# A change to a kernel

A Trainium2 kernel in raw Bass. Each change is traced through the code before it is run; then its result is given, and at the end why.

## The inputs

From the reference program:

~~~python
kernel_name = 'mk_decoder_postln_d4_seqx_r8_480f0d'
~~~

The reference program's inputs, by name, type and shape:

~~~text
x: float32 [8, 256, 256]
ctx_2048: float32 [8, 64, 256]
mask_BxS2_bk0: bool [8, 64]
L0_attn_W_qkv: float32 [768, 256]
L0_attn_b_qkv: float32 [768]
L0_attn_W_out: float32 [256, 256]
L0_attn_b_out: float32 [256]
L0_xattn_Wq: float32 [256, 256]
L0_xattn_bq: float32 [256]
L0_xattn_Wkv: float32 [256, 512]
L0_xattn_bkv: float32 [512]
L0_xattn_Wp: float32 [256, 256]
L0_xattn_bp: float32 [256]
L0_ffn_w1: float32 [704, 256]
L0_ffn_w2: float32 [704, 256]
L0_ffn_w3: float32 [256, 704]
L1_attn_w_qkv: float32 [5120, 256]
L1_attn_w_o: float32 [256, 2048]
L1_attn_q_norm_w: float32 [128]
L1_attn_q_norm_b: float32 [128]
L1_attn_k_norm_w: float32 [128]
L1_attn_k_norm_b: float32 [128]
L1_xattn_wq: float32 [256, 256]
L1_xattn_bq: float32 [256]
L1_xattn_wkv: float32 [512, 256]
L1_xattn_bkv: float32 [512]
L1_xattn_wp: float32 [256, 256]
L1_xattn_bp: float32 [256]
L1_ffn_w1: float32 [1024, 256]
L1_ffn_g1: float32 [256]
L1_ffn_w2: float32 [1024, 256]
L1_ffn_g2: float32 [256]
L1_ffn_w3: float32 [256, 1024]
L1_ffn_g3: float32 [1024]
L2_attn_Wq: float32 [256, 256]
L2_attn_Wk: float32 [256, 256]
L2_attn_Wv: float32 [256, 256]
L2_attn_Wo: float32 [256, 256]
L2_attn_rms_w: float32 [256]
L2_xattn_Wq: float32 [256, 256]
L2_xattn_Wg: float32 [256, 256]
L2_xattn_bg: float32 [256]
L2_xattn_Wkv: float32 [512, 256]
L2_xattn_Wo: float32 [256, 256]
L2_ffn_gate_w: float32 [1024, 256]
L2_ffn_gate_b: float32 [1024]
L2_ffn_val_w: float32 [1024, 256]
L2_ffn_val_b: float32 [1024]
L2_ffn_out_w: float32 [256, 1024]
L2_ffn_out_b: float32 [256]
L3_attn_Wq: float32 [256, 4096]
L3_attn_Wk: float32 [256, 512]
L3_attn_Wv: float32 [256, 512]
L3_attn_Wo: float32 [4096, 256]
L3_attn_q_norm_w: float32 [128]
L3_attn_k_norm_w: float32 [128]
L3_ffn_w_gate: float32 [1024, 256]
L3_ffn_w_up: float32 [1024, 256]
L3_ffn_w_down: float32 [256, 1024]
~~~

## The kernel

This version passes the check below. Parts that the changes do not touch are left out, as marked.

~~~python
from contextlib import ExitStack
import numpy as np
import concourse.bass as bass
from concourse import mybir
P = 128
SEQS = 8
TOK = 256
TT = TOK // P
DM = 256
KC = DM // P
CTX = 64
HEADS = 16
# ... lines 13 to 28 left out
ACT = mybir.ActivationFunctionType
AX = mybir.AxisListType
BLOBS = [
    ("L0A", [("w", (KC, 3 * DM)), ("wo", (KC, DM)), ("bqk", (2 * KC,)), ("bv", (DM,)), ("bo", (DM,)), ("par", (2,))]),
    ("L0X", [("wq", (KC, DM)), ("wk", (KC, DM)), ("wv", (KC, DM)), ("wp", (KC, DM)), ("bq", (DM,)), ("bk", (DM,)),
             ("bv", (KC,)), ("bp", (DM,))]),
    ("L0F", [("w1", (KC, F704)), ("w2", (KC, F704)), ("w3", (6, DM))]),
    ("L1A", [("wq", (KC, 2048)), ("wg", (KC, 2048)), ("wk", (KC, 512)), ("wv", (KC, 512)), ("wo", (16, DM)),
             ("gb", (4, WIDE)), ("gbs", (4, WIDE)), ("cs", (TT, 2, WIDE))]),
    ("L1X", [("wq", (KC, DM)), ("wp", (KC, DM)), ("wk", (KC, DM)), ("wv", (KC, DM)),
             ("bq", (KC,)), ("bk", (KC,)), ("bv", (DM,)), ("bp", (DM,)), ("hm", (HEADS // KC,)), ("um", (2,))]),
    ("L1F", [("w1", (KC, F1024)), ("w2", (KC, F1024)), ("w3", (8, DM)), ("g1", (DM,)), ("g2", (DM,)), ("g3", (F1024,))]),
    ("L2A", [("wqk", (KC, 512)), ("wv", (KC, DM)), ("wo", (PCH, DM)), ("rms", (PCH,)), ("cs", (TT, 2, DM)),
             ("qd", (HEADS,)), ("kd", (HEADS,)), ("dm", (HEADS, P)), ("hb", (P,))]),
    ("L2X", [("wq", (KC, DM)), ("wg", (KC, DM)), ("wk", (KC, DM)), ("wv", (KC, DM)), ("wo", (KC, DM)), ("bg", (DM,)),
             ("bd", (136,))]),
    ("L2F", [("w1", (KC, F1024)), ("w2", (KC, F1024)), ("w3", (8, DM)), ("b1", (F1024,)), ("b2", (F1024,)), ("b3", (DM,)),
             ("bm", (4,))]),
    ("L3A", [("wq", (KC, 4096)), ("wk", (KC, 512)), ("wv", (KC, 512)), ("wo", (32, DM)), ("gb", (4, WIDE)),
             ("gbs", (4, WIDE)), ("cs", (TT, 2, WIDE))]),
    ("L3X", [("cr", (SEQS, DM))]),
    ("L3F", [("w1", (KC, F1024)), ("w2", (KC, F1024)), ("w3", (8, DM)), ("h128", (P,))]),
]
CONSTS = [("ident", (P,)), ("causal", (P,)), ("cT", (KC, SEQS, CTX))]
def columns(shape):
    return int(np.prod(shape))
def width(entries):
    return sum(columns(s) for _, s in entries)
class Views(dict):
    def __init__(self, tile, entries):
        at = 0
        for name, shape in entries:
            n = columns(shape)
            ap = tile[:, at:at + n]
            if len(shape) == 2:
                ap = ap.rearrange("p (a b) -> p a b", a=shape[0])
            if len(shape) == 3:
                ap = ap.rearrange("p (a b c) -> p a b c", a=shape[0], b=shape[1])
            self[name] = ap
            at += n
class Counted:
    def __init__(self, eng, own):
        self.eng, self.own, self.count = eng, own, {}
    def __call__(self, ins, sem=None, free=False):
        sem = self.own if sem is None else sem
        ins.then_inc(sem, 1)
        self.count[id(sem)] = self.count.get(id(sem), 0) + 1
        if not free:
            self.eng.wait_ge(sem, self.count[id(sem)])
class Core:
    def __init__(self, nc, ctx):
        self.nc, self.ctx = nc, ctx
        big = max(width(e) for n, (_, e) in enumerate(BLOBS) if n % 2)
        small = max(width(e) for n, (_, e) in enumerate(BLOBS) if n % 2 == 0)
        self.region = [self.sb("weights_a", [P, small]), self.sb("weights_b", [P, big])]
        self.X = self.sb("X", [P, (SEQS + 2) * TT, DM])
        self.const = self.sb("const", [P, width(CONSTS)])
        self.k = Views(self.const, CONSTS)
        self.idb = self.sb("idb", [P, P], BF16)
        self.idh = self.sb("idh", [P, P], F16)
        self.causal = self.sb("causal_bf", [P, P], BF16)
        self.ones = self.sb("ones", [P, P])
        self.mhalf = self.sb("mhalf", [P, 16])
        self.eps = self.sb("eps", [P, 1])
        self.magic = self.sb("magic", [P, 1])
        self.mask = self.sb("mask", [P, SEQS * CTX // 4], U32)
        self.Xc = self.sb("Xc", [P, TT, DM])
        self.XT = self.sb("XT", [P, KC, TOK])
        self.R = self.sb("R", [P, TT, DM])
        self.On = self.sb("On", [P, TT, DM])
        self.oT = self.sb("oT", [P, KC, TOK])
        self.st = self.sb("st", [P, TT, 6])
        self.mv = self.sb("mv", [P, TT, 2])
        self.ve = self.sb("ve", [P, TT])
        self.rs = self.sb("rs", [P, TT])
        self.ps = ctx.enter_context(nc.psum_tensor("ps", [P, 8, 512], F32))
        self.loaded = [ctx.enter_context(nc.semaphore(f"loaded_{name}")) for name, _ in BLOBS]
    def sb(self, name, shape, dt=F32):
        return self.ctx.enter_context(self.nc.sbuf_tensor("s_" + name, shape, dt))
    def bank(self, n, dt=F32):
# ... lines 109 to 114 stand in the diff
        self.sems = []
        self.tag = BLOBS[n][0]
        self.w = Views(core.region[n % 2], BLOBS[n][1])
        self.loaded = core.loaded[n]
        (self.x_copied, self.xT_made, self.xT_ready, self.y_made, self.var_ready, self.rstd_ready,
         self.vec_step, self.on_ready, self.oT_made, self.oT_ready, self.y_read) = self.sem(
            "x_copied", "xT_made", "xT_ready", "y_made", "var_ready", "rstd_ready", "vec_step", "on_ready", "oT_made",
            "oT_ready", "y_read")
    def __enter__(self):
        return self
    def __exit__(self, *a):
        self.ctx.close()
    def sb(self, name, shape, dt=F32):
        return self.ctx.enter_context(self.nc.sbuf_tensor(f"{self.tag}_{name}", shape, dt))
    def sem(self, *names):
        new = [self.ctx.enter_context(self.nc.semaphore(f"{self.tag}_{name}")) for name in names]
        self.sems += new
        return new
    def clear(self):
        with self.nc.Block() as block:
            @block.gpsimd
            def _(pool):
                numbers = sorted(s.num for s in self.sems)
                first = numbers[0]
                for n, after in zip(numbers, numbers[1:] + [None]):
                    if after != n + 1:
                        pool.sem_clear(range(first, n + 1))
                        first = after
    def vec_take_x(self, v, i):
        c = self.core
        v(v.eng.tensor_copy(c.Xc[:], c.X[:, bass.ds((i + 1) * TT, TT), :]), self.x_copied)
    def pe_turn_x(self, pe, bank=0, t=0):
        c = self.core
        pe.wait_ge(self.x_copied, t + 1)
        xt = c.bank(bank).rearrange("p (k t) -> p k t", k=KC)
        for k in range(KC):
            for j in range(TT):
                last = pe.transpose(xt[:, k, j * P:(j + 1) * P], c.Xc[:, j, k * P:(k + 1) * P], c.k["ident"])
        last.then_inc(self.xT_made, 1)
    def pe_turn_rows(self, pe, bank=0, t=0):
        c = self.core
        if t:
            pe.wait_ge(self.xT_ready, t)
        xt = c.bank(bank).rearrange("p (k t) -> p k t", k=KC)
        for k in range(KC):
            for j in range(TT):
                last = pe.transpose(xt[:, k, j * P:(j + 1) * P], c.X[:, (t + 1) * TT + j, k * P:(k + 1) * P], c.k["ident"])
        last.then_inc(self.xT_made, 1)
    def act_xT(self, a, bank=0, t=0):
        c = self.core
        a.wait_ge(self.xT_made, t + 1)
        a.copy(c.XT[:], c.bank(bank).rearrange("p (k t) -> p k t", k=KC)).then_inc(self.xT_ready, 1)
    def pe_project_rows(self, pe, w, turn_bank=2, bank=1):
        pe.wait_ge(self.on_ready, TT)
        self.pe_turn_on(pe, turn_bank)
        self.pe_project_on(pe, w, bank)
    def pe_turn_on(self, pe, turn_bank=2):
        c = self.core
        o = c.bank(turn_bank).rearrange("p (k t) -> p k t", k=KC)
        for k in range(KC):
            for j in range(TT):
                last = pe.transpose(o[:, k, j * P:(j + 1) * P], c.On[:, j, k * P:(k + 1) * P], c.k["ident"])
        last.then_inc(self.oT_made, 1)
    def pe_project_on(self, pe, w, bank=1, t=0, tiles=range(TT)):
        c = self.core
        pe.wait_ge(self.oT_ready, t + 1)
        for j in tiles:
            last = project(pe, c.bank(bank)[:, j * DM:(j + 1) * DM], lambda k: c.oT[:, k, j * P:(j + 1) * P],
                           lambda k: w[:, k, :])
        if j == TT - 1:
            last.then_inc(self.y_made, 1)
    def act_oT(self, a, turn_bank=2, t=0):
        c = self.core
        a.wait_ge(self.oT_made, t + 1)
        a.copy(c.oT[:], c.bank(turn_bank).rearrange("p (k t) -> p k t", k=KC)).then_inc(self.oT_ready, 1)
    def vec_norm(self, v, i, bank, bias=None, apart=False):
        c = self.core
        e = v.eng
        e.wait_ge(self.y_made, 1)
        y = c.ps[:, bank:bank + TT, 0:DM] if apart else c.bank(bank).rearrange("p (j d) -> p j d", j=TT)
# ... lines 195 to 220 left out
    def vec_add_y(self, v, at, bank, bias, t=0):
# ... lines 222 to 257 left out
def over(ap, n):
    return ap.rearrange("p (o d) -> p o d", o=1).broadcast_to([ap.shape[0], n, ap.shape[1]])
def spread(ap, n):
    return ap.rearrange("p (h o) -> p h o", o=1).broadcast_to([ap.shape[0], ap.shape[1], n])
# ... lines 262 to 265 left out
def causal_scores(pe, c, bank, q, k, K=slice(0, P)):
    for j in range(TT):
# ... lines 268 to 270 left out
        last = pe.matmul(out[:, j * P:(j + 1) * P], c.idb[:], c.causal[:], start=False, stop=True)
# ... lines 272 to 276 left out
def sublayer_l0_attn(core, n, prefetch):
# ... lines 278 to 296 left out
    with Sublayer(core, n) as S:
# ... lines 298 to 387 left out
        with nc.Block() as block:
# ... lines 389 to 392 left out
            def _(pe):
                def scores(p):
# ... lines 395 to 405 left out
                    for x in range(2):
                        for j in range(TT):
                            last = pe.matmul(c.bank(2 * (p % 2) + x)[:, 2 * j * P:(2 * j + 1) * P], c.idb[:], c.causal[:], start=False,
# ... lines 409 to 525 left out
def sublayer_l0_cross(core, n, prefetch):
# ... lines 527 to 555 left out
    with Sublayer(core, n) as S:
# ... lines 557 to 587 left out
        def turn_rows(pe, bank, j):
            for ch in range(QCH):
                last = pe.transpose(c.bank(bank, BF16)[:, ch * P:(ch + 1) * P], rq[:, j, ch * P:(ch + 1) * P], c.idb[:])
# ... lines 591 to 919 left out
def sublayer_l0_ffn(core, n, prefetch):
# ... lines 921 to 924 left out
    with Sublayer(core, n) as S:
# ... lines 926 to 935 left out
        mean_pe, mean_act, mean_vec = mean_abs(S, parts, F704 * DM, tot, mean, flat(hT[:, 0])[:, 0:parts[2].shape[1]])
# ... lines 937 to 1073 left out
class TernaryWeights(Sublayer):
    def __init__(self, core, n, kind, scratch=None, junk=2):
        self.core, self.nc = core, core.nc
# ... lines 1077 to 1081 left out
        self.norms, self.biases = kind == "L1F", kind == "L2F"
# ... lines 1083 to 1093 left out
        if self.norms:
# ... lines 1095 to 1101 left out
    def pe_sums(self, pe, bank=0):
# ... lines 1103 to 1123 left out
    def act_magic(self, a, m):
        a.wait_ge(self.inv_ready, 1)
        if m == 2 and self.norms:
            a.wait_ge(self.last_sums_ready, 2)
        if self.norms:
# ... lines 1129 to 1142 left out
    def vec_sum(self, v):
        v.eng.wait_ge(self.loaded, 16)
        v(v.eng.tensor_reduce(self.tot[:, 0:1], self.parts[0], AX.X, ALU.add, apply_absolute_value=True), self.sums_ready, free=True)
        if not self.norms:
            v(v.eng.memset(self.nmagic[:], -MAGIC), free=True)
    def vec_scales(self, v):
# ... lines 1149 to 1151 left out
        if self.norms:
# ... lines 1153 to 1166 left out
    def vec_round(self, v, m, step):
        e, part = v.eng, self.parts[m]
        out = flat(self.Wb[m][:, 0:KC] if m < 2 else self.Wb[m][:])
        if self.norms:
# ... lines 1171 to 1186 left out
def sublayer_ternary_ffn(core, n, prefetch, kind, T=None):
# ... lines 1188 to 1190 left out
    norms, biases, hadamard = kind == "L1F", kind == "L2F", kind == "L3F"
    levels = 128.0 if hadamard else 127.0
    least = {"L1F": 1e-4, "L2F": 1e-5, "L3F": 1e-5}[kind]
    XQ = 2 if norms else 1
# ... lines 1195 to 1200 left out
    with Sublayer(core, n) as S:
# ... lines 1202 to 1206 left out
        if norms:
# ... lines 1208 to 1215 left out
        rq = S.sb("rq", [P, NT, 3]) if norms else rc
# ... lines 1217 to 1220 left out
        if norms:
# ... lines 1222 to 1227 left out
        if hadamard:
# ... lines 1229 to 1237 left out
        if norms:
            xsum_ready, xmean_ready, xrr_ready, hsum_ready, hmean_ready, hrr_ready = S.sem(
                "xsum_ready", "xmean_ready", "xrr_ready", "hsum_ready", "hmean_ready", "hrr_ready")
        if biases:
            xi_zeroed, rp_step, rp_ready, xb_ready, xb_used = S.sem(
                "xi_zeroed", "rp_step", "rp_ready", "xb_ready", "xb_used")
        if hadamard:
            u_ready, u_turned, uT_ready, had_made = S.sem("u_ready", "u_turned", "uT_ready", "had_made")
        hq_turned = S.sem("hq_turned_0", "hq_turned_1")
        def row(t):
            return c.X[:, TT + t, :]
        with nc.Block() as block:
            @block.sync
            def _(sp):
                prefetch(sp)
                for t in range(NT):
                    sp.wait_ge(hround_ready, t + 1)
                    if t >= 2:
                        sp.wait_ge(hiT_ready, t - 1)
                    sp.dma_start_transpose(out=hqT[:, t % 2, :].rearrange("p (c q) -> p c q", q=P), in_=hq[:, t % 2, :]).then_inc(
                        hq_turned[t % 2], 16)
                    if last_stage and t >= 7 and t % 2:
                        sp.wait_ge(rows_done, t - 5)
                        store(c, sp, (t - 7) // 2)
                if last_stage:
                    for i in range(SEQS - 3, SEQS):
                        sp.wait_ge(rows_done, TT * (i + 1))
                        store(c, sp, i)
            @block.tensor
            def _(pe):
                def turn_inputs(t):
                    pe.wait_ge(xi_ready, t + 1)
                    if biases:
                        pe.wait_ge(rp_ready, t + 1)
                    if t:
                        pe.wait_ge(xiT_ready, t)
                    o = c.bank(0, BF16)[:, 0:XQ * KX * P].rearrange("p (q k t) -> p q k t", q=XQ, k=KX)
                    for q in range(XQ):
                        for k in range(KX):
                            last = pe.transpose(o[:, q, k, :], xi[:, t % 2, q, k * P:(k + 1) * P], c.idb[:])
                    last.then_inc(xi_turned, 1)
                def gates(t, hf):
                    pe.wait_ge(xiT_ready, t + 1)
                    g = t * NH + hf
                    if g == 0:
                        pe.wait_ge(T.w_ready, 2)
                        if biases:
                            pe.wait_ge(T.brow_ready, 2)
                    if g >= 2:
                        pe.wait_ge(gu_used, g - 1)
                    for u in range(2):
                        last = project(pe, c.bank(1 + 2 * (g % 2) + u), lambda k: xiT[:, t % 2, u if norms else 0, k, :],
                                       lambda k: Wb[u][:, k, hf * 512:(hf + 1) * 512], KX)
                    last.then_inc(gu_made, 1)
                def turn_hidden(t):
                    pe.wait_ge(u_ready, t + 1)
                    if t:
                        pe.wait_ge(hround_ready, t)
                    for ch in range(FCH):
                        last = pe.transpose(c.bank(5 + ch // 4)[:, (ch % 4) * P:(ch % 4 + 1) * P],
                                            hb[:, t % 2, ch * P:(ch + 1) * P], c.k["ident"])
                        if ch % 4 == 3:
                            last.then_inc(u_turned, 1)
                def transform(t):
                    for ch in range(FCH):
                        if ch % 4 == 0:
                            pe.wait_ge(uT_ready, 2 * t + ch // 4 + 1)
                        last = pe.matmul(c.bank(5 + ch // 4)[:, (ch % 4) * P:(ch % 4 + 1) * P], uT[:, ch, :], w["h128"],
                                         start=True, stop=True)
                    last.then_inc(had_made, 1)
                def down(t):
                    pe.wait_ge(hiT_ready, t + 1)
                    if t:
                        pe.wait_ge(S.var_ready, t)
                    else:
                        pe.wait_ge(T.w_ready, 3)
                    project(pe, c.bank(7)[:, 0:DM], lambda k: hiT[:, t % 2, k * P:(k + 1) * P],
                            lambda k: Wb[2][:, k, :], FCH).then_inc(y_tile, 1)
                if made_here:
                    T.pe_sums(pe)
                for s in range(NT + LAG):
# ... lines 1319 to 1324 stand in the diff
                        turn_inputs(s)
                    if hadamard and 2 <= s < NT + 2:
                        transform(s - 2)
                    if s >= LAG:
# ... lines 1329 to 1334 stand in the diff
                    if t:
                        a.wait_ge(xsum_ready, t)
                    a.activation(xs[:], row(t), ACT.Square, accum_out=ss[:, t, 0:1]).then_inc(xsum_ready, 1)
                def silu(t, hf):
                    g = t * NH + hf
                    if g >= 2:
                        a.wait_ge(gu_used, g - 1)
                    a.wait_ge(gu_made, g + 1)
                    a.activation(gt[:, g % 2, :], c.bank(1 + 2 * (g % 2)), ACT.Silu,
                                 scale=f[:, t, 0:1]).then_inc(silu_ready, 1)
                def round_input(t):
                    a.wait_ge(xscale_ready, t + 1)
                    if t >= 2:
                        a.wait_ge(xi_ready, t - 1)
                    for q in range(XQ):
                        x = qx[:, q, :] if norms else row(t)
                        last = a.activation(xq[:, t % 2, q, :], x, ACT.Copy, scale=rq[:, t, q:q + 1])
                    last.then_inc(xround_ready, 1)
                def round_hidden(t):
                    a.wait_ge(hscale_ready, t + 1)
                    if hadamard:
                        x = c.ps[:, 5:7, :].rearrange("p a b -> p (a b)")
                    else:
                        x = qh[:] if norms else h[:, t % HB, :]
                    if t >= 2:
                        a.wait_ge(hq_turned[t % 2], 16 * (t // 2))
                    a.activation(hq[:, t % 2, :], x, ACT.Copy, scale=rq[:, t, 2:3]).then_inc(hround_ready, 1)
                def norm(t):
                    a.wait_ge(shift_ready, t + 1)
                    a.activation(row(t), c.R[:, t % 2, :], ACT.Identity, bias=shift[:, t % 2:t % 2 + 1],
                                 scale=c.rs[:, t % 2:t % 2 + 1]).then_inc(rows_done, 1)
                if norms:
                    square_input(0)
                if made_here:
                    T.act_sum(a, 2)
                    T.act_sum(a, 1)
                    T.act_logs(a)
                    T.act_magic(a, 0)
                for s in range(NT + LAG + 1):
                    if GL <= s < NT + GL:
                        silu(s - GL, 0)
                        silu(s - GL, 1)
                    if norms and s + 1 < NT:
                        square_input(s + 1)
                    if s < NT:
                        round_input(s)
                    if biases and s > LAG:
                        norm(s - LAG - 1)
                    if made_here and s == 0:
                        T.act_magic(a, 1)
                    if GL + 2 <= s < NT + GL + 2:
                        round_hidden(s - GL - 2)
                    if hadamard and 2 <= s < NT + 2:
                        for x in range(2):
                            a.wait_ge(u_turned, 2 * (s - 2) + x + 1)
                            a.copy(flat(uT[:, 4 * x:4 * x + 4, :]), c.bank(5 + x)).then_inc(uT_ready, 1)
                    if s < NT:
                        a.wait_ge(xi_turned, s + 1)
                        a.copy(xiT[:, s % 2, :, :, :].rearrange("p q k t -> p (q k t)"),
                               c.bank(0, BF16)[:, 0:XQ * KX * P]).then_inc(xiT_ready, 1)
                    if norms and s == 0:
                        T.act_magic(a, 2)
                    if GL + 3 <= s < NT + GL + 3 and not hadamard:
                        t = s - GL - 3
                        a.wait_ge(hq_turned[t % 2], 16 * (t // 2 + 1))
                        if t >= 2:
                            a.wait_ge(y_tile, t - 1)
                        a.copy(hiT[:, t % 2, :], hqT[:, t % 2, :]).then_inc(hiT_ready, 1)
                    if norms and 1 <= s <= NT:
                        a.wait_ge(gu_used, s * NH)
                        if s > 1:
                            a.wait_ge(hsum_ready, s - 1)
                        a.activation(hs[:], h[:, (s - 1) % HB, :], ACT.Square,
                                     accum_out=ss[:, s - 1, 1:2]).then_inc(hsum_ready, 1)
            @block.vector
            def _(eng):
                v = Counted(eng, S.vec_step)
                def input_mean(t):
                    eng.wait_ge(xsum_ready, t + 1)
                    v(eng.tensor_scalar(ms[:, t, 0:1], ss[:, t, 0:1], 1.0 / DM, 1e-8, ALU.mult, ALU.add), xmean_ready)
                def input_factor(t):
                    b_ = am2[:, t, 0:XQ] if norms else am2[:, t, 0:1].to_broadcast([P, 2])
                    v(eng.tensor_tensor(f[:, t, 0:2], b_, wsc[:, 0:2], ALU.mult))
                def scale_input(t):
                    last = XQ - 1
                    if norms:
# ... lines 1421 to 1430 left out
                    v(eng.reciprocal(rc[:, t, 0:XQ], am2[:, t, 0:XQ]), None if norms else xscale_ready, free=not norms)
                    if norms:
# ... lines 1433 to 1435 left out
                def quantize_input(t):
# ... lines 1437 to 1443 left out
                    v(eng.tensor_scalar(o, x, levels - 1.0 if hadamard else levels, None, ALU.min), xi_ready, free=True)
# ... lines 1445 to 1465 left out
                def scale_and_add(s):
                    t, o = s - GL - 1, s - LAG
                    hidden, output = 0 <= t < NT, 0 <= o < NT
                    if hidden:
                        x = h[:, t % HB, :]
                        a_, b_, r_ = (y[:, t, 2:3] for y in (am, am2, rc))
                        if norms:
# ... lines 1473 to 1476 left out
                        elif hadamard:
# ... lines 1478 to 1490 left out
                    if hidden and norms:
# ... lines 1492 to 1497 left out
                    if hidden:
                        v(eng.reciprocal(r_, b_), None if norms else hscale_ready, free=not norms)
                        if norms:
# ... lines 1501 to 1516 left out
                if norms:
# ... lines 1518 to 1525 left out
                for s in range(NT + LAG + 1):
# ... lines 1527 to 1529 left out
                    if norms and 2 <= s < NT + 2:
                        hidden_mean(s - 2)
                    if norms and s + 1 < NT:
# ... lines 1533 to 1539 left out
                    if norms and s == 2:
                        T.vec_round(v, 2, 2)
                    if hadamard and 1 <= s <= NT:
                        across_chunks(s - 1)
                    if hadamard and 4 <= s < NT + 4:
# ... lines 1545 to 1549 left out
            def _(g):
# ... lines 1551 to 1554 left out
                def inverse_scales(t):
# ... lines 1556 to 1562 left out
                    for a_ in range(3):
                        src = rp[:, a_ % 2, :]
                        wide = src.rearrange("p (u o) -> p u o", o=1).broadcast_to([P, 2, 3])
# ... lines 1566 to 1577 left out
                if norms:
                    power(0, 0, xmean_ready, xrr_ready)
                for s in range(NT + LAG):
# ... lines 1581 to 1584 left out
                    if norms and 2 <= s < NT + 2:
                        power(s - 2, 1, hmean_ready, hrr_ready)
                    if norms and s + 1 < NT:
# ... lines 1588 to 1598 left out
def sublayer_l1_cross(core, n, prefetch):
# ... lines 1600 to 1605 left out
    with Sublayer(core, n) as S:
# ... lines 1607 to 1761 left out
        with nc.Block() as block:
# ... lines 1763 to 1847 left out
            def _(eng):
# ... lines 1849 to 1857 left out
                def outputs(b):
# ... lines 1859 to 1862 left out
                    for j in range(TT):
                        o = c.bank(1 + j)[:, 0:PAIRS * VW].rearrange("p (g c) -> p g c", g=PAIRS)
                        v(eng.reciprocal(ri[:], o[:, :, 2 * DH:]))
                        v(eng.tensor_tensor(Ob[:, j, :].rearrange("p (g u d) -> p g u d", u=2, d=DH),
                                            o[:, :, 0:2 * DH].rearrange("p g (u d) -> p g u d", u=2),
                                            ri[:].rearrange("p g (u o) -> p g u o", o=1).broadcast_to([P, PAIRS, 2, DH]),
# ... lines 1869 to 1924 left out
    before = {(i, g): tasks[k - 1][1:] if k else None for k, (_, i, g) in enumerate(tasks)}
# ... lines 1926 to 2735 left out
                    for j in range(TT):
                        o_ = c.bank(3 + j)[:, 0:KC * CW].rearrange("p (f d) -> p f d", f=KC)
                        v(eng.tensor_scalar(den[:, j, :].rearrange("p (f h) -> p f h", f=KC), o_[:, :, P:CW], 1e-6, 2.0,
                                            ALU.add, ALU.mult), free=j == 0)
                    v(eng.reciprocal(z[:], den[:]))
                    for j in range(TT):
                        o_ = c.bank(3 + j)[:, 0:KC * CW].rearrange("p (f d) -> p f d", f=KC)
                        for f in range(KC):
                            v(eng.tensor_tensor(heads_of(O[:, j, f * P:(f + 1) * P], HC), heads_of(o_[:, f, 0:P], HC),
                                                spread(z[:, j, f * HC:(f + 1) * HC], DH), ALU.mult), free=j * KC + f < 3)
                    eng.wait_ge(g_ready, t + 1)
                    if t:
                        eng.wait_ge(S.oT_made, t)
                    v(eng.scalar_tensor_tensor(out=c.On[:], in0=gt[:, t % 2], scalar=1.0, in1=O[:], op0=ALU.add, op1=ALU.mult),
                      S.on_ready, free=True)
                for s in range(NS + 4):
                    t = s - 1
                    if 0 <= t < NS:
                        eng.wait_ge(q_made, t + 1)
                        v(eng.tensor_scalar(qm[:], c.bank(1), 0.0, None, ALU.min), q_min, free=True)
                    if s >= 4:
                        S.vec_norm_scale(v, s - 3, s - 4)
                    if 0 <= t < NS:
                        eng.wait_ge(g_made, t + 1)
                        v(eng.tensor_tensor(gt[:, t % 2], c.bank(2).rearrange("p (j d) -> p j d", j=TT), over(w["bg"], TT),
                                            ALU.add), g_sum, free=True)
                    if 0 <= s - 2 < NS:
                        outputs(s - 2)
                    if 0 <= t < NS:
                        eng.wait_ge(q_exp, t + 1)
                        v(eng.scalar_tensor_tensor(out=qf[:], in0=c.bank(1), scalar=0.0, in1=qe[:], op0=ALU.max, op1=ALU.add),
                          q_ready, free=True)
                    if 0 <= s - 3 < NS:
                        eng.wait_ge(S.y_made, s - 2)
                        v(eng.tensor_tensor(c.R[:], c.X[:, bass.ds((s - 2) * TT, TT), :],
                                            c.bank(6).rearrange("p (j d) -> p j d", j=TT), ALU.add), S.y_read)
                        S.vec_norm_stats(v)
                    if s == 1:
                        T.vec_sum(v)
                    if s == 3:
                        T.vec_scales(v)
                        T.vec_round(v, 0, 0)
                    if s in (4, 5):
                        T.vec_bias_rest(v, s - 4)
                    if s in (6, 7):
                        T.vec_round(v, 0, s - 5)
                    if s == 8:
                        T.vec_round(v, 1, 1)
                        T.vec_round(v, 1, 2)
                    if s == 9:
                        T.vec_round(v, 2, 2)
            @block.gpsimd
            def _(g):
                for t in range(NS):
                    S.pool_rstd(g, t)
        S.clear()
def sublayer_l3_cross(core, n, prefetch, T):
    nc, c = core.nc, core
    NS = SEQS
    with Sublayer(core, n) as S:
        w = S.w
        mk = S.sb("mk", [P, SEQS * CTX])
        mn = S.sb("mn", [P, SEQS * CTX])
        valid = S.sb("valid", [P, SEQS])
        sc = S.sb("sc", [P, TT, CTX])
        pr = S.sb("pr", [P, TT, CTX])
        pT = S.sb("pT", [CTX, TT, P])
        nmx, sm, ri = (S.sb(x, [P, 2, TT]) for x in ("negmax", "sums", "rsums"))
        scores_made, max_ready, exp_ready, turned, turned_ready = S.sem(
            "scores_made", "max_ready", "exp_ready", "turned", "turned_ready")
        with nc.Block() as block:
            @block.sync
            def _(sp):
                prefetch(sp)
            @block.tensor
            def _(pe):
                for s in range(NS + 2):
                    t = s - 2
                    if t >= 0:
                        pe.wait_ge(exp_ready, TT * (t + 1))
# ... lines 2816 to 2821 stand in the diff
                        if t:
                            pe.wait_ge(max_ready, t)
                        for j in range(TT):
                            last = project(pe, c.bank(1)[:, j * CTX:(j + 1) * CTX], lambda k: c.XT[:, k, j * P:(j + 1) * P],
                                           lambda k: c.k["cT"][:, k, t, :])
                        last.then_inc(scores_made, 1)
                    if s == 5:
# ... lines 2829 to 2834 stand in the diff
                        if t:
                            pe.wait_ge(S.y_read, TT * t)
                        else:
                            pe.wait_ge(S.loaded, 16)
                        for j in range(TT):
# ... lines 2840 to 2845 stand in the diff
                    t = s - 2
                    if t >= 0:
                        a.wait_ge(turned, t + 1)
                        if t:
                            a.wait_ge(S.y_made, t)
                        a.copy(pT[:].rearrange("p j t -> p (j t)"), c.bank(2)[0:CTX, 0:TOK]).then_inc(turned_ready, 1)
                    if s < NS:
                        S.act_xT(a, t=s)
                    t = s - 1
                    if 0 <= t < NS:
                        a.wait_ge(max_ready, t + 1)
                        for j in range(TT):
                            a.activation(pr[:, j, :], sc[:, j, :], ACT.Exp, bias=nmx[:, t % 2, j:j + 1],
                                         accum_out=sm[:, t % 2, j:j + 1]).then_inc(exp_ready, 1)
                    if s in (3, 4):
                        T.act_sum(a, 5 - s)
                    if s in (6, 7):
                        T.act_magic(a, s - 5)
                    if s == 8:
                        T.act_round_last(a)
                T.act_warm(a)
            @block.vector
            def _(eng):
                v = Counted(eng, S.vec_step)
                v(eng.tensor_copy(mk[:], c.mask[:].bitcast(U8)))
                v(eng.tensor_scalar(mn[:], mk[:], -NEG, NEG, ALU.mult, ALU.add))
                v(eng.tensor_reduce(valid[:], heads_of(mk[:], SEQS), AX.X, ALU.max))
                v(eng.tensor_scalar(mk[:], mk[:], float(DM) ** -0.5, None, ALU.mult))
                for s in range(NS + 3):
                    if s >= 3:
                        S.vec_norm_scale(v, s - 2, s - 3)
                    t = s - 1
                    if 0 <= t < NS:
                        masks = [heads_of(m_[:], SEQS)[:, t, :] for m_ in (mk, mn)]
                        eng.wait_ge(scores_made, t + 1)
                        if t:
                            eng.wait_ge(exp_ready, TT * t)
                        s_ = c.bank(1)[:, 0:TT * CTX].rearrange("p (j m) -> p j m", j=TT)
                        v(eng.tensor_tensor(sc[:], s_, over(masks[0], TT), ALU.mult))
                        v(eng.tensor_tensor(sc[:], sc[:], over(masks[1], TT), ALU.add))
                        v(eng.tensor_reduce(nmx[:, t % 2, :], sc[:], AX.X, ALU.max, negate=True), max_ready)
                    t = s - 2
                    if 0 <= t < NS:
                        eng.wait_ge(exp_ready, TT * (t + 1))
                        v(eng.reciprocal(ri[:, t % 2, :], sm[:, t % 2, :]))
                        v(eng.tensor_scalar(ri[:, t % 2, :], ri[:, t % 2, :], valid[:, bass.ds(t, 1)], None, ALU.mult))
                        eng.wait_ge(S.y_made, t + 1)
                        for j in range(TT):
                            v(eng.scalar_tensor_tensor(out=c.R[:, j, :], in0=c.bank(3)[:, j * DM:(j + 1) * DM],
                                                       scalar=ri[:, t % 2, j:j + 1], in1=c.X[:, (t + 1) * TT + j, :],
                                                       op0=ALU.mult, op1=ALU.add), S.y_read)
                        S.vec_norm_stats(v)
                    if s == 3:
                        T.vec_sum(v)
                    if s == 5:
                        T.vec_scales(v)
                        T.vec_round(v, 0, 0)
                    if s in (6, 7):
                        T.vec_round(v, 0, s - 5)
                    if s == 8:
                        T.vec_round(v, 1, 1)
                        T.vec_round(v, 1, 2)
                    if s == 9:
                        T.vec_round(v, 2, 2)
            @block.gpsimd
            def _(g):
                for t in range(NS):
                    S.pool_rstd(g, t)
        S.clear()
def ternary(kind):
    return lambda core, n, prefetch: sublayer_ternary_ffn(core, n, prefetch, kind)
def cross_and_ternary(cross, kind, scratch=False):
    def run(core, n, prefetch, prefetch_next):
        at = width(BLOBS[n][1])
        with TernaryWeights(core, n + 1, kind, core.region[n % 2][:, at:] if scratch else None) as T:
            cross(core, n, prefetch, T)
            sublayer_ternary_ffn(core, n + 1, prefetch_next, kind, T)
    return run
def grouped(kind):
    return lambda core, n, prefetch: sublayer_grouped_attn(core, n, prefetch, kind)
# ... lines 2926 to 2932 left out
def build(nc, x, mask, const, blobs, out):
    ctx = ExitStack()
    with ctx:
        core = Core(nc, ctx)
        x_loaded = ctx.enter_context(nc.semaphore("x_loaded"))
        made = ctx.enter_context(nc.semaphore("made"))
        core.x_rest = ctx.enter_context(nc.semaphore("x_rest"))
        core.stored = ctx.enter_context(nc.semaphore("stored"))
        core.out = out.rearrange("b (t p) d -> p (b t) d", p=P)
# ... lines 2942 to 2945 left out
        with nc.Block() as block:
# ... lines 2947 to 2965 left out
            def _(v):
                v.wait_ge(x_loaded, 32)
                v.tensor_copy(core.idb[:], core.k["ident"])
# ... lines 2969 to 2985 left out
def _kxn(w):
    return w.reshape(w.shape[0] // P, P, w.shape[1]).transpose(1, 0, 2)
def _rows(b):
    return np.broadcast_to(b.reshape(1, -1), (P, b.size))
# ... lines 2990 to 2996 left out
def _pad_heads(w):
    z = np.zeros(w.shape[:-1] + (HEADS, PAD), w.dtype)
    z[..., :DH] = w.reshape(w.shape[:-1] + (HEADS, DH))
    return z.reshape(w.shape[:-1] + (HEADS * PAD,))
def _layout(a):
# ... lines 3002 to 3021 left out
    def turn_halves(m, heads):
        return m.reshape(m.shape[0], heads, WIDE)[:, :, halves].reshape(m.shape[0], heads * WIDE)
# ... lines 3024 to 3063 left out
    while had.shape[0] < P:
# ... lines 3065 to 3068 left out
def kernel(**inputs):
# ... lines 3070 to 3075 left out
    arrays["mask"] = np.ascontiguousarray(np.broadcast_to(m, (P, m.shape[1])))
# ... lines 3077 to 3080 left out
    def blob(entries, part):
        flat = [np.asarray(part[name]).reshape(P, -1) if name in part else np.zeros((P, columns(shape)), np.float32)
                for name, shape in entries]
        for f, (name, shape) in zip(flat, entries):
            assert f.shape[1] == columns(shape), (name, f.shape, shape)
# ... lines 3086 to 3090 left out
    aps = {k: nc.dram_tensor(k, v.shape, mybir.dt.from_np(v.dtype), kind="ExternalInput").ap() for k, v in arrays.items()}
# ... lines 3092 to 3095 left out
~~~

## The check

Each version is built for the chip and then run in the instruction-level simulator with its race detector on. The run must end, and the outputs must be finite and agree with the reference within bounds. A version can fail by a data race, a semaphore race, a deadlock, NaN or inf, wrong values, a read of memory that it has not written, or a refusal by the build. The simulator fills memory that was never written with NaN and refuses most reads of bytes that still belong to an earlier tile.

## Change 1, to the kernel above

~~~diff
--- before.py
+++ after.py
@@ -109,6 +109,12 @@
         b = self.ps[:, n, :]
         return b if dt is F32 else b.bitcast(dt)
 class Sublayer:
+    def pe_idle_work(self, pe, out, n):
+        c = self.core
+        width_ = out.shape[-1]
+        rhs = c.idb[:].rearrange("p (o d) -> p o d", o=1).broadcast_to([P, width_ // P, P])
+        for _ in range(n):
+            pe.matmul(out.rearrange("p (o d) -> p o d", d=P), c.idb[:], rhs, start=True, stop=True)
     def __init__(self, core, n):
         self.core, self.nc = core, core.nc
         self.ctx = ExitStack()
@@ -1319,6 +1325,8 @@
                     if GL <= s < NT + GL:
                         gates(s - GL, 0)
                         gates(s - GL, 1)
+                    if norms:
+                        S.pe_idle_work(pe, c.bank(5), 8)
                     if hadamard and 2 <= s < NT + 2:
                         turn_hidden(s - 2)
                     if hadamard and s < NT:
@@ -1329,6 +1337,8 @@
                         down(s - LAG)
                     if not hadamard and s < NT:
                         turn_inputs(s)
+                    if norms:
+                        S.pe_idle_work(pe, c.bank(5), 8)
             @block.scalar
             def _(a):
                 def square_input(t):
@@ -2816,6 +2826,7 @@
                         for j in range(TT):
                             last = pe.transpose(c.bank(2)[0:CTX, j * P:(j + 1) * P], pr[:, j, :], c.k["ident"])
                         last.then_inc(turned, 1)
+                        S.pe_idle_work(pe, c.bank(6), 2)
                     t = s - 1
                     if 0 <= t < NS:
                         pe.wait_ge(S.xT_ready, t + 1)
@@ -2829,6 +2840,7 @@
                         T.pe_sums(pe, 7)
                     if s < NS:
                         S.pe_turn_rows(pe, t=s)
+                    S.pe_idle_work(pe, c.bank(6), 3)
                     t = s - 2
                     if t >= 0:
                         pe.wait_ge(turned_ready, t + 1)
@@ -2840,6 +2852,7 @@
                             last = pe.matmul(c.bank(3)[:, j * DM:(j + 1) * DM], pT[:, j, :], w["cr"][0:CTX, t, :],
                                              start=True, stop=True)
                         last.then_inc(S.y_made, 1)
+                    S.pe_idle_work(pe, c.bank(6), 3)
             @block.scalar
             def _(a):
                 for s in range(NS + 2):
~~~

### Trace

1. The hunks, in order.
- Hunk 1 adds `Sublayer.pe_idle_work(pe, out, n)`: `n` matmuls with `c.idb[:]` stationary, a broadcast view of `c.idb` moving, output `out` rearranged with `d=P`, `start=True, stop=True`. No semaphore.
- Hunk 2, ternary FFN PE loop: 8 such matmuls into `c.bank(5)` after the `gates` calls, under `if norms`.
- Hunk 3, same loop: 8 more into bank 5 at the end of each trip, under `if norms`.
- Hunk 4, `sublayer_l3_cross`: 2 into `c.bank(6)` after `last.then_inc(turned, 1)`.
- Hunk 5, same loop: 3 into bank 6 after `S.pe_turn_rows`, on every trip.
- Hunk 6, same loop: 3 into bank 6 at the end of every trip.

2. Shapes. `c.bank(n)` is `self.ps[:, n, :]`, [128, 512] fp32, so `width_` = 512 and `width_ // P` = 4. `rhs` is [128, 1, 128] broadcast to [128, 4, 128], bf16, SBUF. The output view is [128, 4, 128] fp32, contiguous. K = 128, M = 128, N = 512. The Trainium skill, "PSUM — Partial Sum Buffer", limits one matmul output to one bank of 512 fp32 columns; 512 × 4 = 2048 bytes fills it exactly. Both operands are bf16 in SBUF and the output is fp32 in PSUM. Dim 0 of `rhs` is still the partition dim. The middle dim has step 0; whether a step-0 moving operand is accepted, the Trainium skill does not say. That point stays open.

3. Who writes `idb` before the new reads? `v.tensor_copy(core.idb[:], core.k["ident"])` in the block in `build`, after `v.wait_ge(x_loaded, 32)`. No other writer is printed. The new reads sit in the blocks of L1F and L3X, later than `turn_rows` of layer 0, which reads the same tile on the same engine. The lines that order the set-up block before the sublayers (2969 to 2985) are left out. The values are an identity, so each dummy product is finite, and no printed line reads it.

4. Bank 5 in L1F: is it used by another engine? `norms` is `kind == "L1F"`, `hadamard` is `kind == "L3F"`, so with `norms` true `hadamard` is false. Banks on PE in this kind:
- `turn_inputs`: bank 0.
- `gates`: `1 + 2 * (g % 2) + u`; g = 0 gives 1, 2; g = 1 gives 3, 4; the pattern repeats to the last g.
- `down`: bank 7.
- `turn_hidden` and `transform`: banks 5 and 6, called only under `hadamard`.
On ScalarE, `silu` reads bank 1 or 3, the `xiT` copy reads bank 0, `round_hidden` reads `c.ps[:, 5:7, :]` only `if hadamard`, else `qh[:]`, and the `uT` copy from `c.bank(5 + x)` is under `hadamard`. The printed lines leave bank 5 to the dummies alone. The vector bodies (1445 to 1465, 1501 to 1516) are left out. `T.pe_sums(pe)` takes the default `bank=0`; its body is left out.

5. Writes after writes on bank 5. Trip s = 0: 8 dummies (with no `gates` before them if GL > 0), `turn_inputs(0)`, 8 dummies. A middle trip: two `gates`, 8 dummies, `down`, `turn_inputs`, 8 dummies. The last trip s = NT + LAG − 1: 8 dummies, `down(NT − 1)`, 8 dummies. All writes to bank 5 are full-array matmuls on one queue. The Trainium skill, "TensorE: Matmul & The Clock Gate", states that matmuls start and end in program order, so these writes are ordered among themselves.

6. Accumulation groups. Could `start=True` clear the written-bits of an open group? The zero region is the bank of the output only, 5 or 6. Each call stands between whole `project` calls or whole transpose runs, never inside one, and the `project` groups use banks 1 to 4 and 7 (L1F), 1 (L3X). No group loses its bits.

7. Bank 6 in L3X. Printed uses: `pe_turn_rows` and `act_xT` bank 0 by default; scores bank 1, read by `s_ = c.bank(1)[:, 0:TT * CTX]`; transposes bank 2, read by the `pT` copy; the output matmul bank 3, read by `scalar_tensor_tensor`; `T.pe_sums(pe, 7)` at s = 5. The read of `c.bank(6)` before `S.y_read` belongs to the L2X function, a different block nine sublayer positions aside from L1F and four before L3X in `BLOBS` order. Suspicion: does `pe_sums` or the T helper code reach a second bank? With argument 7, `bank + 1` would be 8, outside the 8 banks, so the passing code cannot use it. The bodies of `pe_sums`, `act_logs`, `vec_scales` and `act_warm` are left out; the printed lines show no other user of bank 6.

8. The L3X loop by hand, NS = 8, s = 0 to 9. s = 0: `pe_turn_rows(t=0)`, 3 dummies, 3 dummies. s = 1: scores for t = 0, `pe_turn_rows(t=1)`, 3 + 3. s = 5: wait `exp_ready` ≥ 8, transposes, 2 dummies, scores t = 4, `pe_sums` in bank 7, turn, 3 dummies, output t = 3, 3 dummies. s = 9: wait `exp_ready` ≥ 16, transposes, 2 dummies, 3 dummies, output t = 7 with `y_made` reaching 8, 3 dummies. Counts of `turned`, `scores_made`, `xT_made`, `y_made` are unchanged, since the helper has no `then_inc` and no `wait_ge`. `last` in the helper is never assigned, and each `last.then_inc` precedes the call. Nothing new can block or meet a wait early.

9. The tail of each block. The last dummies carry no increment. Who touches the bank next? After L3X comes L3F with `hadamard`, which uses banks 5 and 6. Its first access to bank 6 is a PE write, `turn_hidden(0)` for ch = 4 to 7, later on the same queue than the trailing dummies, so in program order by step 5. The first foreign read is the ScalarE copy after `a.wait_ge(u_turned, 2 * (s - 2) + x + 1)`, value 2 for x = 1 at s = 2, and that increment rides on the ch = 7 transpose, which ends after every earlier matmul. `round_hidden` reads later still. That closes bank 6.

10. After L1F comes L2A, whose body is left out. A reader of bank 5 there needs a matmul result first, and that matmul follows the dummies on PE. A vector or scalar write to bank 5 at the head of L2A is not printed. At the entry side, the last L1X read of bank 5 and the last L3A read of bank 6 lie in earlier blocks with `S.clear()` in a block of its own between; the first dummies in L1F at s = 0 have at most `T.pe_sums` before them, so they rest on the block boundary, as does the semaphore clear itself.

11. No SBUF or PSUM space is added. `TernaryWeights` inherits the method without effect on its own `__init__`.

12. Weighing. No printed line shows a second engine on bank 5 in L1F or on bank 6 in L3X, no count moves, and no dummy result is read. The riskiest new access is the trailing unsignalled write to bank 6 before L3F, closed by `a.wait_ge(u_turned, 2 * (s - 2) + x + 1)` with matmul order. The remaining risks are the step-0 moving operand at build and a use of those banks in unprinted lines. The version is expected to pass.

Verdict before the run: it passes the check (chance of passing: 82 in 100).

### Result

The version passed the check. It also gave the right result on a Trainium2 chip.

## Why change 1 passed

A near version failed with a data race:

~~~text
PsumBankConflict: PSUM bank conflict (core 0): Activation READ(ps) and the earlier PE WRITE(ps) both use PSUM bank 0, partitions 0-31, and nothing orders them: the earlier instruction is PE instruction #11720 and engine Activation is only synchronized with PE instructions through #11716.
Prior Instruction I-42544 :  PE Matmult out=[dt.float32@ps_set+256:[[4096, 128], [1, 256]]] in=[dt.bfloat16@s_idb_set:[[128, 128], [0, 2], [1, 128]], dt.bfloat16@s_idb_set:[[128, 128], [1, 128]]] start_tensor_calc=True stop_tensor_calc=True tile_size=(128, 128) tile_position=(0, 0) 
[cut]
~~~

From that version to this one:

~~~diff
--- before.py
+++ after.py
@@ -1328,6 +1328,4 @@
                     if norms:
                         S.pe_idle_work(pe, c.bank(5), 8)
-                    if hadamard:
-                        S.pe_idle_work(pe, c.bank(0)[:, 2 * P:4 * P], 4)
                     if hadamard and 2 <= s < NT + 2:
                         turn_hidden(s - 2)
@@ -1342,6 +1340,4 @@
                     if norms:
                         S.pe_idle_work(pe, c.bank(5), 8)
-                    if hadamard:
-                        S.pe_idle_work(pe, c.bank(0)[:, 2 * P:4 * P], 4)
             @block.scalar
             def _(a):
~~~

The dummy matmuls carry no semaphore, so they are safe only in a bank that no other engine touches meanwhile. The rule is in the Trainium skill, "PSUM — Partial Sum Buffer": two engines on one bank and quadrant at once collide, even at disjoint columns. The message applies the same rule.

This version holds by its choice of bank. `S.pe_idle_work(pe, c.bank(5), 8)` stands under `if norms`, and the printed readers of banks 5 and 6 in the FFN stand under `hadamard`, another kind. In `sublayer_l3_cross` the printed lines use banks 0, 1, 2, 3 and 7 and leave bank 6 free.

The near version also ended each `hadamard` trip with `S.pe_idle_work(pe, c.bank(0)[:, 2 * P:4 * P], 4)`. I-42544 is such a matmul: offset 256, 256 columns, `s_idb` as both operands. The reader is cut from the message; it is likely the `xiT` copy from `c.bank(0, BF16)`, which waits only on `xi_turned`. That increment rides on the last transpose of `turn_inputs`. The gap from #11716 to #11720 is 4, which fits 4 dummies directly behind it, likely on the first trip. The copy also stands in the passing kernel, where the next PE write to bank 0 waits on `pe.wait_ge(xiT_ready, t)`. The near version on a chip: not run.

The trace in hindsight. The forecast was right. Steps 4 and 7 decided it by listing the users of banks 5 and 6; step 9 closed the hand-over to L3F.

Step 7 is false in "nine sublayer positions aside from L1F and four before L3X": in `BLOBS`, L2X is two after L1F and three before L3X. The conclusion does not depend on it.

Steps 3, 4, 7 and 10 rested on left-out lines: the set-up ordering, the vector bodies, `pe_sums` and L2A. The pass shows no unordered use of those banks there. The doubt of step 2 is settled: the step-0 moving operand built, and the kernel with it gave the right result on the chip.

To carry over. When unsignalled filler matmuls are added to keep TensorE busy, list every ScalarE and VectorE access to the target PSUM bank for each kind that reaches the call, and for the block that follows. Free columns in a bank that another engine reads are not enough.
